# A change to a kernel

A Trainium2 kernel in raw Bass. Each change is traced through the code before it is run; then its result is given, and at the end why.

## The inputs

From the reference program:

~~~python
kernel_name = 'mk_decoder_postln_d2_seqx_r8_e2c3ec'
~~~

The reference program's inputs, by name, type and shape:

~~~text
x: float32 [8, 100, 128]
ctx_1024: float32 [8, 1444, 128]
L0_attn_in_proj_w: float32 [512, 128]
L0_attn_conv_w: float32 [256, 4]
L0_attn_conv_b: float32 [256]
L0_attn_x_proj_w: float32 [40, 256]
L0_attn_dt_proj_w: float32 [256, 8]
L0_attn_dt_proj_b: float32 [256]
L0_attn_A_log: float32 [256, 16]
L0_attn_D: float32 [256]
L0_attn_conv_wb: float32 [256, 4]
L0_attn_conv_bb: float32 [256]
L0_attn_x_proj_wb: float32 [40, 256]
L0_attn_dt_proj_wb: float32 [256, 8]
L0_attn_dt_proj_bb: float32 [256]
L0_attn_A_b_log: float32 [256, 16]
L0_attn_D_b: float32 [256]
L0_attn_out_proj_w: float32 [128, 256]
L0_xattn_Wq: float32 [128, 128]
L0_xattn_bq: float32 [128]
L0_xattn_Wk: float32 [128, 128]
L0_xattn_bk: float32 [128]
L0_xattn_Wv: float32 [128, 128]
L0_xattn_bv: float32 [128]
L0_xattn_Wo: float32 [128, 128]
L0_xattn_bo: float32 [128]
L0_ffn_w_freq_real: float32 [128, 128]
L0_ffn_w_freq_imag: float32 [128, 128]
L0_ffn_bias: float32 [128]
L1_attn_Wq: float32 [128, 128]
L1_attn_bq: float32 [128]
L1_attn_Wk: float32 [128, 32]
L1_attn_bk: float32 [32]
L1_attn_Wv: float32 [128, 32]
L1_attn_bv: float32 [32]
L1_attn_Wo: float32 [128, 128]
L1_attn_bo: float32 [128]
L1_xattn_Wq: float32 [128, 512]
L1_xattn_Wk: float32 [128, 512]
L1_xattn_Wv: float32 [128, 512]
L1_xattn_Wo: float32 [512, 128]
L1_xattn_bo: float32 [128]
L1_ffn_router_prob: float32 [4, 256, 4]
L1_ffn_norm_w: float32 [128]
L1_ffn_norm_b: float32 [128]
L1_ffn_q_w: float32 [128, 128]
L1_ffn_q_b: float32 [128]
L1_ffn_k_w: float32 [128, 128]
L1_ffn_k_b: float32 [128]
L1_ffn_v_w: float32 [128, 128]
L1_ffn_v_b: float32 [128]
L1_ffn_o_w: float32 [128, 128]
L1_ffn_o_b: float32 [128]
~~~

## The kernel

This version passes the check below. Parts that the changes do not touch are left out, as marked.

~~~python
from contextlib import ExitStack
import numpy as np
import concourse.bass as bass
from concourse import mybir
F32 = mybir.dt.float32
BF16 = mybir.dt.bfloat16
ALU = mybir.AluOpType
ACT = mybir.ActivationFunctionType
X_AXIS = mybir.AxisListType.X
D = 128
B, L = 8, 100
T = B * L
HT = T // 2
S = 1444
NST, DR, NC = 16, 8, 4
KT = 12
# ... lines 17 to 22 stand in the diff
TERMS = [(0, 0), (0, 1), (0, 2), (1, 0), (1, 1), (2, 0)]
def build(nc, a):
    with ExitStack() as ctx:
        def sb(name, shape, dt=F32):
            return ctx.enter_context(nc.sbuf_tensor(name, shape, dt))
        def sem(name):
            return ctx.enter_context(nc.semaphore(name))
        X_ = [sb("x_even", [128, T]), sb("x_odd", [128, T])]
        X = [x[:, :] for x in X_]
# ... lines 32 to 34 left out
        CT = [sb("ctxT0", [128, S]), sb("ctxT1", [128, S])]
        wts = {}
# ... lines 37 to 41 left out
        PS = ctx.enter_context(nc.psum_tensor("ps", [128, 8, 512], F32))
        def carve(at):
            pos = [at]
            def f32(n):
                pos[0] += n
                assert pos[0] <= ARENA_W, pos[0]
                return arena[:, pos[0] - n:pos[0]]
            def b16(n):
                return f32((n + 1) // 2).bitcast(BF16)
            return f32, b16
# ... lines 52 to 55 left out
        ld = {g: sem("ld_" + g) for g in LOADS}
        z_ready, mean_ready, cent_ready, sq_ready = sem("z_ready"), sem("mean_ready"), sem("cent_ready"), sem("sq_ready")
        var_ready, ln_ready, rstd_ready, x_ready = sem("var_ready"), sem("ln_ready"), sem("rstd_ready"), sem("x_ready")
        op_done = sem("op_done")
        out_stored = sem("out_stored")
        ctx_ld = [sem("ctx_loaded0"), sem("ctx_loaded1")]
        def pe_ln(n, src, ready, count):
            for j in range(2):
                nc.tensor.wait_ge(ready, count + j + 1)
# ... lines 65 to 68 left out
        def dve_ln(n, src, dst, ready):
            for j in range(2):
                nc.vector.wait_ge(mean_ready, 2 * (n - 1) + j + 1)
                nc.vector.tensor_tensor(half(CEN, j), half(src, j), PS[:, j, 0:HT], ALU.subtract).then_inc(cent_ready, 1)
            for j in range(2):
                nc.vector.wait_ge(rstd_ready, 2 * (n - 1) + j + 1)
                nc.vector.tensor_tensor(half(dst, j), half(CEN, j), half(SQ, j), ALU.mult).then_inc(ready, 1)
        def act_ln(k):
# ... lines 77 to 79 left out
            for j in range(2):
                nc.scalar.wait_ge(var_ready, 2 * (k - 1) + j + 1)
                nc.scalar.activation(half(SQ, j), PS[:, 2 + j, 0:HT], ACT.Ln, bias=wts["eps"][:, 0:1]).then_inc(ln_ready, 1)
# ... lines 83 to 93 left out
        def pe_x(k):
            nc.tensor.wait_ge(x_ready, 2 * k)
        f32, b16 = carve(0)
# ... lines 97 to 123 left out
        inproj, xp_ready, pads, sz_ready = sem("inproj"), sem("xp_ready"), sem("pads_zero"), sem("sz_ready")
        tap0, conv_dve, u_ready = sem("tap0"), sem("conv_dve"), sem("u_ready")
        xproj, bc_hi, bc_r1, bc_mid, bc_ready, dtr_ready = sem("xproj"), sem("bc_hi"), sem("bc_r1"), sem("bc_mid"), sem("bc_ready"), sem("dtr_ready")
        dtproj, sp_act, relu_ready, dt_ready, dtu_ready = sem("dtproj"), sem("sp_act"), sem("relu_ready"), sem("dt_ready"), sem("dtu_ready")
        sel_ready, aexp, aneg, diag_ready = sem("sel_ready"), sem("aexp"), sem("aneg"), sem("diag_ready")
        dec_zeroed, b_copied = sem("dec_zeroed"), sem("b_copied")
        dec_ready, win_ready, scanned, g_ready = sem("dec_ready"), sem("win_ready"), sem("scanned"), sem("g_ready")
        b_ready, c_ready, y_added, yz_ready = sem("b_bcast"), sem("c_bcast"), sem("y_added"), sem("yz_ready")
        def pe_mamba():
            nc.tensor.wait_ge(ld["mamba"], 16 * LOADS["mamba"])
            for e in range(4):
                for j in range(2):
                    m = nc.tensor.matmul(PS[:, 2 * e + j, 0:HT], wts["w_in"][:, e * 128:(e + 1) * 128], half(X[0], j), start=True, stop=True)
# ... lines 137 to 143 left out
                        m = nc.tensor.matmul(PS[:, 2 * d + j, 0:HT], wts["w_xp"][:, d, h, :], half(U[d][h], j), start=(h == 0), stop=(h == 1))
# ... lines 145 to 163 left out
            def bcast(bank, which, d, done):
                for j in range(2):
                    m = nc.tensor.matmul(PS[:, bank + j, 0:HT], which, BC[d][:, j * HT:(j + 1) * HT], start=True, stop=True)
                m.then_inc(done, 1)
# ... lines 168 to 172 left out
                    m = nc.tensor.matmul(PS[:, 4 + 2 * h + j, 0:HT], wts["ident"][:, :], half(G[h], j), start=False, stop=last, skip_group_check=True)
# ... lines 174 to 203 left out
        def tap(d, h, k):
            at = k if d == 0 else 2 * (NC - 1) - k
# ... lines 206 to 208 left out
        def act_mamba():
            nc.scalar.wait_ge(ld["mamba"], 16 * LOADS["mamba"])
# ... lines 211 to 220 left out
            for d in range(2):
                for h in range(2):
                    nc.scalar.activation(by_batch(CACC[d][h]), tap(d, h, 0), ACT.Identity,
                                         bias=wts["conv_b"][:, 2 * d + h:2 * d + h + 1], scale=wts["conv_w"][:, 4 * (2 * d + h):4 * (2 * d + h) + 1]).then_inc(tap0, 1)
            nc.scalar.activation(SEL, wts["sel32"][:, :].unsqueeze(2).broadcast_to([128, 2 * NST, 128]), ACT.Copy).then_inc(sel_ready, 1)
# ... lines 226 to 231 left out
            for d in range(2):
                nc.scalar.wait_ge(xproj, d + 1)
                nc.scalar.activation(two(BC[d]), PS[:, 2 * d:2 * d + 2, 0:HT], ACT.Copy).then_inc(bc_hi, 1)
                nc.scalar.activation(two(DTR[d])[32:32 + DR], PS[32:32 + DR, 2 * d:2 * d + 2, 0:HT], ACT.Copy).then_inc(dtr_ready, 1)
            for d in range(2):
                for h in range(2):
# ... lines 238 to 240 left out
                    nc.scalar.activation(two(v), PS[:, 4 + 2 * h:6 + 2 * h, 0:HT], ACT.Abs, bias=wts["dt_b"][:, n:n + 1]).then_inc(sp_act, 1)
# ... lines 242 to 244 left out
                    nc.scalar.activation(v, v, ACT.Ln, bias=wts["one"][:, 0:1]).then_inc(sp_act, 1)
            nc.scalar.wait_ge(aneg, 1)
            def copy_b(m_, k):
# ... lines 248 to 250 left out
                nc.scalar.activation(two(BSB[k]), PS[:, 0:2, 0:HT], ACT.Copy).then_inc(b_copied, 1)
            def decay(n, d, k, copy):
                m_ = n + d * NST
                cols = (1, L) if d == 0 else (0, L - 1)
                for h in range(2):
                    nc.scalar.wait_ge(scanned, 2 * m_ + h + 3)
                    nc.scalar.activation(by_batch(DEC[d][h])[:, :, cols[0]:cols[1]], by_batch(DT[d][h])[:, :, cols[0]:cols[1]], ACT.Exp,
                                         scale=ANEG[:, bass.ds(n + (2 * d + h) * NST, 1)]).then_inc(dec_ready, 1)
# ... lines 259 to 270 left out
        def pool_mamba():
            nc.gpsimd.wait_ge(dtu_ready, 4)
            for d in range(2):
                with nc.gpsimd.Fori(0, NST // 2) as pair:
                    for k in range(2):
                        m_ = pair * 2 + (k + d * NST)
                        nc.gpsimd.wait_ge(b_copied, m_ + 1)
                        for h in range(2):
                            nc.gpsimd.wait_ge(scanned, 2 * m_ + h + 1)
                            nc.gpsimd.tensor_tensor(WIN[k][h], DTU[d][h], BSB[k], ALU.mult).then_inc(win_ready, 1)
        def dve_mamba():
# ... lines 282 to 286 left out
            nc.vector.wait_ge(ld["mamba"], 16 * LOADS["mamba"])
            for d in range(2):
                for h in range(2):
                    nc.vector.tensor_scalar(DIAG[d][h], wts["ident"][:, :], wts["d_skip"][:, 2 * d + h:2 * d + h + 1], None, ALU.mult).then_inc(diag_ready, 1)
            for d in range(2):
                for h in range(2):
                    n = 2 * d + h
                    nc.vector.wait_ge(tap0, n + 1)
                    for k in range(1, NC):
# ... lines 296 to 298 left out
                        nc.vector.scalar_tensor_tensor(out=c, in0=tap(d, h, k), scalar=wts["conv_w"][:, 4 * n + k:4 * n + k + 1],
                                                       in1=c, op0=ALU.mult, op1=ALU.add).then_inc(conv_dve, 1)
            nc.vector.wait_ge(aexp, 1)
            nc.vector.tensor_scalar(ANEG, ANEG, -1.0, None, ALU.mult).then_inc(aneg, 1)
            for d in range(2):
# ... lines 304 to 307 left out
                nc.vector.tensor_tensor(two(R1)[64:128], PS[64:128, 2 * d:2 * d + 2, 0:HT], two(BC[d])[64:128], ALU.subtract).then_inc(bc_r1, 1)
# ... lines 309 to 311 left out
                nc.vector.tensor_tensor(BC[d][96:128], R1[96:128], BC[d][96:128], ALU.subtract).then_inc(bc_ready, 1)
            for d in range(2):
                for h in range(2):
# ... lines 315 to 321 left out
                    nc.vector.tensor_tensor(DTU[d][h], DT[d][h], U[d][h], ALU.mult).then_inc(dtu_ready, 1)
            for d in range(2):
                with nc.vector.Fori(0, NST // 2) as pair:
                    for k in range(2):
                        m_ = pair * 2 + (k + d * NST)
                        for h in range(2):
# ... lines 328 to 330 left out
                            if d == 0:
                                i = nc.vector.tensor_tensor_scan(H[h], DEC[d][h], WIN[k][h], 0.0, ALU.mult, ALU.add)
                            else:
                                i = nc.vector.tensor_tensor_scan(H[h][:, ::-1], DEC[d][h][:, ::-1], WIN[k][h][:, ::-1], 0.0, ALU.mult, ALU.add)
                            i.then_inc(scanned, 1)
                        nc.vector.wait_ge(c_ready, m_ + 1)
                        for h in range(2):
                            nc.vector.wait_ge(y_added, 2 * m_ + h + 1)
                            nc.vector.wait_ge(scanned, 2 * m_ + h + 5)
                            nc.vector.tensor_tensor(two(G[h]), two(H[h]), PS[:, 2:4, 0:HT], ALU.mult).then_inc(g_ready, 1)
            nc.vector.wait_ge(y_added, 2 + 4 * NST)
            nc.vector.wait_ge(sz_ready, 2)
            for h in range(2):
                nc.vector.tensor_tensor(two(YZ[h]), two(SZ[h]), PS[:, 4 + 2 * h:6 + 2 * h, 0:HT], ALU.mult).then_inc(yz_ready, 1)
            dve_residual(1, None)
        f32, b16 = carve(0)
        KST = [b16(8 * S).rearrange("p (g n) -> p g n", g=8) for _ in range(2)]
# ... lines 348 to 365 stand in the diff
        PRO = 5
# ... lines 367 to 375 stand in the diff
        mx_mm, mx_read, mxc_ready, mt_mm = sem("mx_mm"), sem("mx_read"), sem("mxc_ready"), sem("mt_mm")
        den_mm, rd_ready, accn_ready = sem("den_mm"), sem("rd_ready"), sem("accn_ready")
        def job(name, b, more):
            bank, turn = JOBS[more][name]
            return bank, b * 4 + (PRO + 1 + turn)
# ... lines 381 to 387 stand in the diff
                    body(pair * 2 + u, u, 2)
            body(B - 2, 0, 1)
            body(B - 1, 1, 0)
        def waits(engine, *pairs):
            for _, n in pairs:
                if not isinstance(n, int):
# ... lines 394 to 396 left out
        def own_register(engine, value):
            if isinstance(value, int):
# ... lines 399 to 402 left out
        def loads_until(b, u, n):
            return (b - u) * (n // 2) + n
        def pe_k(c, u, bank, free):
            at, n = KC[c]
            nc.tensor.wait_ge(job_free[bank], free)
            nc.tensor.matmul(PS[:, 6 + bank, 0:n], wts["l0_wk"][:, :], CT[u][:, at:at + n], start=True, stop=True).then_inc(k_mm, 1)
        def pe_v(c, u, bank, free):
            nc.tensor.wait_ge(job_free[bank], free)
            for i in range(4):
                n = rows(4 * c + i)
                at = (4 * c + i) * 128
# ... lines 414 to 431 stand in the diff
            for j in range(2):
                nc.tensor.matmul(PS[:, 4 + j, 0:HT], wts["l0_wq"][:, :], half(X[1], j), start=True, stop=True).then_inc(q_mm, 1)
            n = 0
            for b in range(2):
                nc.tensor.wait_ge(ctx_ld[b], 16)
# ... lines 437 to 449 stand in the diff
                nc.tensor.wait_ge(exp_done, b * UNITS + (4 * kt + 4 + 3))
                for p in range(8):
                    r, j = p // 4, p % 4
                    m = nc.tensor.matmul(PS[32 * j:32 * j + 32, 5, 2 * L * r:2 * L * (r + 1)], VA[u][:, kt, p, :], PT[kt % 2][:, p * 2 * L:(p + 1) * 2 * L],
                                         start=(kt == 0 and r == 0), stop=(kt == KT - 1), skip_group_check=True)
                m.then_inc(pt_free, 1)
            def body(b, u, more):
# ... lines 457 to 465 stand in the diff
                        for i in range(2):
                            p = 2 * g + i
                            m = nc.tensor.matmul(PS[0:n, unit % 3, i * 2 * L:(i + 1) * 2 * L], KST[u][0:97, p, kt * 128:kt * 128 + n], QS[u][0:97, p * 2 * L:(p + 1) * 2 * L],
                                                 start=(i == 0), stop=True, skip_group_check=True)
                        m.then_inc(unit_done, 1)
                        if more:
                            for _ in range(max_units(kt, g)):
                                pe_max(nxt, 1 - u, following)
# ... lines 474 to 476 left out
                    if more and kt in V_AT:
                        pe_v(V_AT.index(kt), 1 - u, *job(f"V{V_AT.index(kt)}", b, more))
                    if more == 2 and kt in K_AT:
                        if kt == K_AT[0]:
# ... lines 481 to 487 stand in the diff
                nc.tensor.wait_ge(job_free[bank], free)
                nc.tensor.matmul(PS[:, 6 + bank, 0:HT], wts["seld"][:, :], AS, start=True, stop=True).then_inc(den_mm, 1)
            steps(nc.tensor, body)
            pe_out(ACC0, wts["l0_wo"], accn_ready, B + 1, 4)
        def ctx_count(b, u):
            return loads_until(b, u, 16)
        def pe_out(acc, w, ready, count, n):
            nc.tensor.wait_ge(ready, count)
            for j in range(2):
# ... lines 497 to 510 stand in the diff
                nc.scalar.activation(half(QP[0], j), half(Q32, j), ACT.Copy).then_inc(q_hi, 1)
# ... lines 512 to 521 stand in the diff
                    nc.scalar.wait_ge(pt_free, b * KT + kt + 1)
                    for g in range(4):
                        unit = 4 * kt + g
# ... lines 525 to 536 stand in the diff
                nc.scalar.activation(RD, PS[:, 6 + bank, 0:HT], ACT.Ln).then_inc(job_free[bank], 1)
# ... lines 538 to 544 stand in the diff
            nc.gpsimd.wait_ge(job_free[bank], free + 1)
# ... lines 546 to 570 stand in the diff
        def dve_vev(c, u, b, bank):
            nc.vector.wait_ge(v_mm, b * 3 + c + 1)
            bias = wts["l0_bv"][:, :].rearrange("p (g n) -> p g n", g=8)
            last = c == 2
            for i in range(4):
                n = rows(4 * c + i)
# ... lines 577 to 590 stand in the diff
                nc.vector.wait_ge(q_mm, j + 1)
                nc.vector.tensor_scalar(half(Q32, j), PS[:, 4 + j, 0:HT], wts["l0_bq"][:, 0:1], DH0, ALU.add, ALU.mult).then_inc(q_cut, 1)
            nc.vector.wait_ge(q_hi, 2)
            nc.vector.wait_ge(q_cut, 2)
            nc.vector.tensor_tensor(QR, Q32, QP[0], ALU.subtract).then_inc(q_cut, 1)
            nc.vector.wait_ge(q_cut, 3)
# ... lines 597 to 615 stand in the diff
                    if more:
                        for g in range(4):
                            for _ in range(max_units(kt, g)):
                                dve_max(nxt, b + 1)
# ... lines 620 to 627 stand in the diff
            steps(nc.vector, body)
            dve_residual(2, wts["l0_bo"][:, 0:1])
        def sp_queries(dst, done, b):
            for t, (pq, _) in enumerate(TERMS):
                for s in range(2):
                    r0 = 16 * t + 8 * s
                    nc.sync.dma_start(dst[r0:r0 + 8, :].rearrange("d (p s q) -> d p s q", p=8, s=2)[:, :, s, :],
                                      a["q_parts"][pq].rearrange("(p s d) n -> s d p n", s=2, d=8)[s][:, :, bass.ds(b * L, L)]).then_inc(done, 16)
        def sp_kstore(c, kb, u, after=()):
            at, n = KC[c]
# ... lines 638 to 644 stand in the diff
            for t, (_, pk) in enumerate(TERMS):
                nc.sync.dma_start(KST[u][16 * t:16 * t + 16, :, at:at + n],
# ... lines 647 to 678 stand in the diff
                        sp_kload(c, b + 2, u)
                if more:
                    sp_mrow(b + 1, 1 - u, job("M", b, more))
                if more == 2:
                    sp_kstore(2, b + 2, u, [(unit_done, b * UNITS + UNITS)])
                    sp_kload(2, b + 2, u)
            steps(nc.sync, body)
        f32, _ = carve(STAGE5_HIGH + 6 * 1024)
        PT_F, QT_F, MIX = f32(128), f32(128), f32(128)
        ft_mm, ft_ev = sem("ft_mm"), sem("ft_ev")
# ... lines 689 to 707 left out
        SMALL_SEMS = {s: sem("small_" + s) for s in (
# ... lines 709 to 743 left out
        def pe_small(q):
# ... lines 745 to 768 left out
            def body(b, u, more):
                for r in range(q.R):
# ... lines 771 to 774 left out
                        m = nc.tensor.transpose(PS[0:L, 4 + h // 4, h % 4 * L:(h % 4 + 1) * L], q.SS[par][0:L, h * L:(h + 1) * L], wts["ident"][0:L, 0:L])
# ... lines 776 to 785 left out
                    for g in range(groups):
                        j, c = g % 4, g // 4
                        at = (4 * r + g) * 32
# ... lines 789 to 801 left out
        def dve_small(q):
            s = q.s
            nc.vector.wait_ge(s["qk_mm"], q.before("qk_mm") + 1)
            nc.vector.tensor_scalar(two(q.QF), PS[:, 0:2, 0:HT], wts[q.w + "bq"][:, 0:1], q.scale, ALU.add, ALU.mult).then_inc(s["q_ready"], 1)
            nc.vector.memset(q.VA, 0.0).then_inc(s["va_zero"], 1)
            nc.vector.wait_ge(s["va_zero"], q.before("va_zero") + 1)
            nc.vector.memset(q.VA[:, :, :, 16:17], 1.0).then_inc(s["va_one"], 1)
            bias = wts[q.w + "bv"][0:L, :].rearrange("p (g n) -> p g n", g=8)
# ... lines 810 to 814 left out
            def maxima(i, par):
# ... lines 816 to 818 left out
                nc.vector.tensor_reduce(nm, sc, X_AXIS, ALU.max).then_inc(s["max_ready"], 1)
                nc.vector.wait_ge(s["max_ready"], q.before("max_ready") + i + 1)
                nc.vector.wait_ge(s["t_mm"], q.before("t_mm") + i + 1)
                nc.vector.tensor_tensor(q.SS[par][0:L, :].rearrange("p (j h n) -> p j h n", j=2, h=4), sc,
                                        nm.unsqueeze(3).broadcast_to([L, 2, 4, L]), ALU.subtract).then_inc(s["subtracted"], 1)
# ... lines 824 to 834 left out
        def act_small(q):
            s = q.s
            nc.scalar.wait_ge(s["qk_mm"], q.before("qk_mm") + 2)
            nc.scalar.activation(two(q.KF), PS[:, 2:4, 0:HT], ACT.Identity, bias=wts[q.w + "bk"][:, 0:1]).then_inc(s["k_ready"], 1)
# ... lines 839 to 843 left out
            def body(b, u, more):
                for r in range(q.R):
# ... lines 846 to 848 left out
                    nc.scalar.activation(two(q.PT[par][0:L, :]), PS[0:L, 4:6, 0:HT], ACT.Copy).then_inc(s["pt_ready"], 1)
# ... lines 850 to 857 left out
        def pool_small(q):
            s = q.s
            nc.gpsimd.wait_ge(x_ready, q.arena_free)
# ... lines 861 to 893 left out
        f32, b16 = carve(0)
# ... lines 895 to 905 left out
        f32, _ = carve(STAGE5_HIGH)
# ... lines 907 to 928 left out
        def pe_max5(unit, u, b):
            c, h = unit // 8, unit % 8
            at, n = KC[c]
# ... lines 932 to 939 left out
            nc.tensor.transpose(PS[0:8, 6, 0:L], MXC5[0:L, 0:8], wts["ident"][0:L, 0:L]).then_inc(mt5_mm, 1)
# ... lines 941 to 991 left out
        def act_xattn5():
# ... lines 993 to 997 left out
            def turned(b):
# ... lines 999 to 1033 left out
        def dve_xattn5():
            nc.vector.wait_ge(x_ready, 8)
# ... lines 1036 to 1047 left out
            def maximum(unit, b):
                c, h = unit // 8, unit % 8
                nc.vector.wait_ge(mx5_mm, b * U5 + unit + 1)
                nc.vector.tensor_reduce(MX5[0:L, h, c:c + 1], PS[0:L, 2 + unit % 2, 0:KC[c][1]], X_AXIS, ALU.max).then_inc(mx5_read, 1)
            def maxc(b):
# ... lines 1053 to 1055 left out
                nc.vector.tensor_reduce(MXC5[0:L, 0:8], MX5[0:L, :, :], X_AXIS, ALU.max, negate=True).then_inc(mxc5, 1)
# ... lines 1057 to 1074 left out
        def sp_context(b, u):
            nc.sync.dma_start(QB5[u], QPJ[:, bass.ds(b * (8 * L), 8 * L)]).then_inc(qb5_ld[u], 16)
            nc.sync.dma_start(CT[u][:, :], a["ctx_t"][bass.ds(b, 1)].rearrange("b p n -> (b p) n")).then_inc(c5_ld[u], 16)
            flat = a["ctx"].rearrange("b s d -> (b s) d")
            nc.sync.dma_start(CN[u][:, 0:KT - 1, :], flat[bass.ds(b * S, 128 * (KT - 1)), :].rearrange("(t p) d -> p t d", p=128)).then_inc(cn_ld[u], 16)
            nc.sync.dma_start(CN[u][0:KLAST, KT - 1, :], flat[bass.ds(b * S + 128 * (KT - 1), KLAST), :]).then_inc(cn_ld[u], 16)
# ... lines 1081 to 1094 left out
        xn_core, xn_ready, x_twice = sem("xn_core"), sem("xn_ready"), sem("x_twice")
# ... lines 1096 to 1103 left out
        def dve_expert_input():
            for e in range(4):
                if e == 0:
                    nc.vector.wait_ge(xn_core, 2)
                nc.vector.tensor_scalar(by_expert(XN, e), by_expert(CEN, e), wts["f_nw"][:, e:e + 1], wts["f_nb"][:, e:e + 1], ALU.mult, ALU.add).then_inc(xn_ready, 1)
# ... lines 1109 to 1116 left out
        def dve_twice_x():
            nc.vector.tensor_scalar(Z, X[1], 2.0, None, ALU.mult).then_inc(x_twice, 1)
# ... lines 1119 to 1128 left out
        def _(sp):
            for s, n in [(scanned, 4), (g_ready, 2), (exp_done, 3), (pt_free, 2), (acc_free, 1), (mx_read, 2), (accn_ready, 1), (job_free[0], 1), (job_free[1], 1),
                         (exp5, 2), (pv5, 2), (ds5, 2), (mx5_read, 2), (co5, 1), (ln5, 1), (den5, 1)]:
                sp.sem_inc(s, n)
            for s, n in SMALL_CREDITS.items():
                sp.sem_inc(SMALL_SEMS[s], n)
            sp.dma_start(X[0], a["x_t"]).then_inc(ld["mamba"], 16)
# ... lines 1136 to 1143 left out
            sp.wait_ge(x_ready, 4)
# ... lines 1145 to 1149 left out
            for j in range(2):
                sp.wait_ge(x_ready, 10 + j + 1)
# ... lines 1152 to 1173 left out
        def _(dve):
# ... lines 1175 to 1177 left out
            dve_ln(2, Z, X[0], x_ready)
            dve_fourier_matrix()
            dve_residual(3, wts["ft_b"][:, 0:1])
            dve_ln(3, Z, X[1], x_ready)
            dve_small(gqa)
            dve_residual(4, wts["g_bo"][:, 0:1])
            dve_ln(4, Z, X[0], x_ready)
            dve_products5()
            dve_xattn5()
            dve_ln(5, Z, X[1], x_ready)
# ... lines 1188 to 1192 left out
            dve_ln(7, Z, X[0], x_ready)
# ... lines 1194 to 1210 left out
            pool_xattn0()
            pool_small(gqa)
            pool_xattn5()
            pool_small(mha)
# ... lines 1215 to 1221 stand in the diff
    "l0_wv": ("l0x", (128, 128)), "l0_bv": ("l0x", (128, 128)), "l0_wo": ("l0x", (128, 4, 128)), "l0_bo": ("l0x", (128, 1)),
    "ft_wr": ("late", (128, 128)), "ft_wi": ("late", (128, 128)), "ft_c": ("late", (128, 128)), "ft_s": ("late", (128, 128)),
    "ft_ns": ("late", (128, 128)), "ft_cd": ("late", (128, 128)), "ft_nsd": ("late", (128, 128)), "ft_b": ("late", (128, 1)),
    "g_wq": ("late", (128, 128)), "g_bq": ("late", (128, 1)), "g_wk": ("late", (128, 128)), "g_bk": ("late", (128, 1)),
# ... lines 1226 to 1231 left out
MAMBA_ONLY = ("w_in", "w_xp", "w_dt", "w_out")
LOADS = {g: sum(x[0] == g for x in W_RESIDENT.values()) + (g == "mamba") for g in ("mamba", "l0x", "late")}
def layout(i):
    import numpy as np
    f = np.float32
    g = {k: np.asarray(v) for k, v in i.items()}
# ... lines 1238 to 1242 left out
    o["ident"] = np.eye(128, dtype=f)
    o["ones_d"] = np.full((128, 128), 1.0 / D, f)
    o["ones"] = np.ones((128, 128), f)
    o["eps"] = np.full((128, 1), EPS, f)
    o["one"] = np.ones((128, 1), f)
    sel = np.zeros((128, 32), f)
# ... lines 1249 to 1254 stand in the diff
    o["seld"] = seld
    ang = 2 * np.pi * ((np.arange(D)[:, None] * np.arange(D)[None, :]) % D) / D
    c, s = np.cos(ang), np.sin(ang)
    o["ft_c"], o["ft_s"], o["ft_ns"], o["ft_cd"], o["ft_nsd"] = (v.astype(f) for v in (c, s, -s, c / D, -s / D))
    L0 = lambda n: g["L0_attn_" + n]
    o["w_in"] = L0("in_proj_w").T
    two_halves = lambda v, w: np.stack([v, w]).reshape(2, 2, 128, -1).transpose(2, 0, 1, 3)
    o["conv_w"] = two_halves(L0("conv_w"), L0("conv_wb")).reshape(128, 16)
    o["conv_b"] = two_halves(L0("conv_b"), L0("conv_bb")).reshape(128, 4)
# ... lines 1264 to 1266 left out
    w = np.zeros((128, 2, 2, 128), f)
    wd = np.zeros((128, 2, 256), f)
# ... lines 1269 to 1274 left out
    o["w_xp"], o["w_dt"] = w, wd
    o["w_out"] = L0("out_proj_w").T.reshape(2, 128, 128).transpose(1, 0, 2)
    def masked(wo, hd):
        n = 16 // hd
        r = np.zeros((128, 2 * n, 128), f)
# ... lines 1280 to 1286 left out
    o["l0_bq"], o["l0_bk"], o["l0_bo"] = col(X0("bq")), col(X0("bk")), col(X0("bo"))
    o["l0_bv"] = np.broadcast_to(X0("bv"), (128, 128))
# ... lines 1289 to 1315 left out
def kernel(**inputs):
# ... lines 1317 to 1322 left out
    a["k_parts"] = nc.dram_tensor("k_parts", (2, 3, 128, S), BF16, kind="Internal").ap()
    a["q_parts"] = nc.dram_tensor("q_parts", (3, 128, T), BF16, kind="Internal").ap()
# ... lines 1325 to 1327 left out
~~~

## The check

Each version is built for the chip and then run in the instruction-level simulator with its race detector on. The run must end, and the outputs must be finite and agree with the reference within bounds. A version can fail by a data race, a semaphore race, a deadlock, NaN or inf, wrong values, a read of memory that it has not written, or a refusal by the build. The simulator fills memory that was never written with NaN and refuses most reads of bytes that still belong to an earlier tile.

## Change 1, to the kernel above

~~~diff
--- before.py
+++ after.py
@@ -17,6 +17,7 @@
 KC = [(0, 512), (512, 512), (1024, 420)]
 KLAST = S - 128 * (KT - 1)
 EPS = 1e-5
+TWO_ONES = float(np.array([0x3F803F80], np.uint32).view(np.float32)[0])
 CHUNK = 512
 STAGE5_HIGH = 25000
 SHIFTED = 96
@@ -348,18 +349,23 @@
         VA = [f32(KT * 256).rearrange("p (t g n) -> p t g n", t=KT, g=8) for _ in range(2)]
         PT = [f32(16 * L) for _ in range(2)]
         K32, KR = f32(S), f32(S)
-        KP = [b16(S) for _ in range(3)]
+        KH = [b16(S) for _ in range(2)]
+        KP = [None, b16(S), b16(S)]
         QM = [b16(16 * L) for _ in range(2)]
         QS = [b16(16 * L) for _ in range(2)]
+        ONE_ROW = b16(S)
         Q32, QR = f32(T), f32(T)
         QP = [b16(T) for _ in range(3)]
         ACC0 = f32(4 * T).rearrange("p (i n) -> p i n", i=4)
         AS, RD = f32(HT), f32(HT)
-        MX, MXC = f32(16 * 3).rearrange("p (h c) -> p h c", c=3), f32(16)
-        MB = b16(L)
+        TILES = -(-16 * L // 128)
+        TLAST = 16 * L - 128 * (TILES - 1)
+        MX, MXC = f32(TILES * 3).rearrange("p (t c) -> p t c", c=3), f32(TILES)
+        MB = b16(128)
         DH0 = 8.0 ** -0.5
         QDMA = 16 * 2 * len(TERMS)
         UNITS = 4 * KT
+        MAXU = 3 * TILES
         JOBS = {2: dict(V0=(0, 0), V1=(1, 0), V2=(0, 1), K0=(1, 1), K1=(0, 2), K2=(1, 2), M=(0, 3), D=(1, 3)),
                 1: dict(V0=(0, 0), V1=(1, 0), V2=(0, 1), M=(1, 1), D=(0, 2)),
                 0: dict(D=(1, -2))}
@@ -367,9 +373,10 @@
         V_AT, K_AT, M_AT, MAX_KT = (0, 1, 2), (3, 4, 5), 10, 10
         q_mm, q_cut, q_hi, qp_st, qs_zero = sem("q_mm"), sem("q_cut"), sem("q_hi"), sem("q_parts_stored"), sem("stack_zero")
         qs_ld, mrow_ld = sem("qs_loaded"), sem("mrow_loaded")
-        qm_ld = [sem("qm_loaded0"), sem("qm_loaded1")]
+        qm_ready, run_max, ones_ld = sem("qm_ready"), sem("run_max"), sem("ones_loaded")
         kp_st = [sem(f"kp_stored{c}") for c in range(3)]
         kst_ld = [[sem(f"kst_loaded{u}_{c}") for c in range(3)] for u in range(2)]
+        k_high, one_row = sem("k_high"), sem("one_row")
         k_mm, k_full, k_cut, v_mm, va_init = sem("k_mm"), sem("k_full"), sem("k_cut"), sem("v_mm"), sem("va_init")
         job_free = [sem("job_free0"), sem("job_free1")]
         unit_done, exp_done, pt_free, acc_free = sem("unit_done"), sem("exp_done"), sem("pt_free"), sem("acc_free")
@@ -381,7 +388,7 @@
         def rows(kt):
             return 128 if kt < KT - 1 else KLAST
         def max_units(kt, g):
-            return (1 if kt < MAX_KT else 0) + (1 if g == 3 and kt < UNITS - 4 * MAX_KT else 0)
+            return 1 if 4 * kt + g < MAXU and kt < MAX_KT else 0
         def steps(engine, body):
             with engine.Fori(0, B // 2 - 1) as pair:
                 for u in range(2):
@@ -414,18 +421,19 @@
                 m = nc.tensor.matmul(PS[0:n, 6 + bank, i * 128:i * 128 + 128], CT[u][:, at:at + n], wts["l0_wv"][:, :], start=True, stop=True)
             m.then_inc(v_mm, 1)
         def pe_max(unit, u, b):
-            c, h = unit // 16, unit % 16
+            t, c = unit // 3, unit % 3
             at, n = KC[c]
-            if h == 0:
-                nc.tensor.wait_ge(kst_ld[u][c], loads_until(b, u, 96))
+            m = 128 if t < TILES - 1 else TLAST
+            if unit < 3:
+                nc.tensor.wait_ge(k_high, b * 3 + c + 1)
             if unit == 0:
-                nc.tensor.wait_ge(qm_ld[u], loads_until(b, u, QDMA))
-            nc.tensor.wait_ge(mx_read, b * UNITS + unit + 1)
-            nc.tensor.matmul(PS[0:L, 3 + unit % 2, 0:n], QM[u][0:96, h * L:(h + 1) * L], KST[u][0:96, h // 2, at:at + n], start=True, stop=True).then_inc(mx_mm, 1)
-        def pe_mt(b, bank, free, count, ready, done):
-            nc.tensor.wait_ge(ready, b + 1)
+                nc.tensor.wait_ge(qm_ready, b + 1)
+            nc.tensor.wait_ge(mx_read, b * MAXU + unit + 1)
+            nc.tensor.matmul(PS[0:m, 3 + unit % 2, 0:n], QM[u][:, t * 128:t * 128 + m], KH[u][:, at:at + n], start=True, stop=True).then_inc(mx_mm, 1)
+        def pe_mt(b, bank, free):
+            nc.tensor.wait_ge(mxc_ready, b + 1)
             nc.tensor.wait_ge(job_free[bank], free)
-            nc.tensor.transpose(PS[0:count, 6 + bank, 0:L], MXC[0:L, 0:count], wts["ident"][0:L, 0:L]).then_inc(done, 1)
+            nc.tensor.transpose(PS[0:TILES, 6 + bank, 0:128], MXC, wts["ident"][:, :]).then_inc(mt_mm, 1)
         def pe_xattn0():
             pe_x(1)
             nc.tensor.wait_ge(ld["l0x"], 16 * LOADS["l0x"])
@@ -437,13 +445,15 @@
                 for c in range(3):
                     pe_k(c, b, n % 2, n // 2 + 1)
                     n += 1
+            nc.tensor.wait_ge(q_cut, 2)
+            for unit in range(MAXU):
+                pe_max(unit, 0, 0)
+            pe_mt(0, n % 2, n // 2 + 1)
+            n += 1
             for c in range(3):
                 pe_v(c, 0, n % 2, n // 2 + 1)
                 n += 1
-            nc.tensor.wait_ge(q_cut, 2)
-            for unit in range(UNITS):
-                pe_max(unit, 0, 0)
-            pe_mt(0, n % 2, n // 2 + 1, 16, mxc_ready, mt_mm)
+            nc.tensor.wait_ge(ones_ld, 32)
             def pv(b, u, kt):
                 if kt == 0:
                     nc.tensor.wait_ge(acc_free, b + 1)
@@ -457,9 +467,11 @@
                 nxt = 0
                 following = own_register(nc.tensor, b + 1)
                 nc.tensor.wait_ge(qs_ld, b * QDMA + QDMA)
-                nc.tensor.wait_ge(mrow_ld, b * 16 + 16)
+                nc.tensor.wait_ge(mrow_ld, b * 32 + 32)
                 for kt in range(KT):
                     n = rows(kt)
+                    if kt % 4 == 0:
+                        nc.tensor.wait_ge(kst_ld[u][kt // 4], loads_until(b, u, 96))
                     for g in range(4):
                         unit = 4 * kt + g
                         nc.tensor.wait_ge(exp_done, b * UNITS + unit + 1)
@@ -481,7 +493,7 @@
                             nc.tensor.wait_ge(ctx_ld[u], ctx_count(b, u) + 16)
                         pe_k(K_AT.index(kt), u, *job(f"K{K_AT.index(kt)}", b, more))
                     if more and kt == M_AT:
-                        pe_mt(b + 1, *job("M", b, more), 16, mxc_ready, mt_mm)
+                        pe_mt(b + 1, *job("M", b, more))
                 pv(b, u, KT - 1)
                 bank, free = job("D", b, more)
                 nc.tensor.wait_ge(acc_free, b + 2)
@@ -497,14 +509,15 @@
                 for i in range(n):
                     m = nc.tensor.matmul(PS[:, 4 + j, 0:HT], w[:, i, :], acc[:, i, j * HT:(j + 1) * HT], start=(i == 0), stop=(i == n - 1))
                 m.then_inc(op_done, 1)
-        def act_kev(c, kb, bank, free):
+        def act_kev(c, kb, u, bank, free):
             at, n = KC[c]
             nc.scalar.wait_ge(k_mm, kb * 3 + c + 1)
             if not isinstance(kb, int) or kb > 0:
                 nc.scalar.wait_ge(kp_st[c], kb * 48)
                 nc.scalar.wait_ge(k_cut, kb * 9 - 9 + 3 * c + 3)
             nc.scalar.activation(K32[:, at:at + n], PS[:, 6 + bank, 0:n], ACT.Identity, bias=wts["l0_bk"][:, 0:1]).then_inc(k_full, 1)
-            nc.scalar.activation(KP[0][:, at:at + n], PS[:, 6 + bank, 0:n], ACT.Identity, bias=wts["l0_bk"][:, 0:1]).then_inc(job_free[bank], 1)
+            nc.scalar.activation(KH[u][:, at:at + n], PS[:, 6 + bank, 0:n], ACT.Identity, bias=wts["l0_bk"][:, 0:1]).then_inc(job_free[bank], 1)
+            nc.scalar.sem_inc(k_high, 1)
         def act_xattn0():
             for j in range(2):
                 nc.scalar.wait_ge(q_cut, j + 1)
@@ -512,10 +525,10 @@
             n = 0
             for b in range(2):
                 for c in range(3):
-                    act_kev(c, b, n % 2, 0)
+                    act_kev(c, b, b, n % 2, 0)
                     n += 1
             nc.scalar.wait_ge(mt_mm, 1)
-            nc.scalar.activation(MB[0:16, :], PS[0:16, 7, 0:L], ACT.Copy).then_inc(job_free[1], 1)
+            nc.scalar.activation(MB[0:TILES, :], PS[0:TILES, 6, 0:128], ACT.Copy).then_inc(job_free[0], 1)
             def body(b, u, more):
                 for kt in range(KT):
                     n = rows(kt)
@@ -525,12 +538,12 @@
                         nc.scalar.wait_ge(unit_done, b * UNITS + unit + 1)
                         nc.scalar.activation(PT[kt % 2][0:n, g * HT:(g + 1) * HT], PS[0:n, unit % 3, 0:HT], ACT.Exp).then_inc(exp_done, 1)
                     if more == 2 and kt in K_AT:
-                        act_kev(K_AT.index(kt), b + 2, *job(f"K{K_AT.index(kt)}", b, more))
+                        act_kev(K_AT.index(kt), b + 2, u, *job(f"K{K_AT.index(kt)}", b, more))
                     if more and kt == M_AT:
                         bank, free = job("M", b, more)
                         nc.scalar.wait_ge(mt_mm, b + 2)
-                        nc.scalar.wait_ge(mrow_ld, b * 16 + 16)
-                        nc.scalar.activation(MB[0:16, :], PS[0:16, 6 + bank, 0:L], ACT.Copy).then_inc(job_free[bank], 1)
+                        nc.scalar.wait_ge(mrow_ld, b * 32 + 32)
+                        nc.scalar.activation(MB[0:TILES, :], PS[0:TILES, 6 + bank, 0:128], ACT.Copy).then_inc(job_free[bank], 1)
                 bank, free = job("D", b, more)
                 nc.scalar.wait_ge(den_mm, b + 1)
                 nc.scalar.wait_ge(accn_ready, b + 1)
@@ -538,7 +551,7 @@
                 nc.scalar.wait_ge(job_free[bank], free + 1)
                 nc.scalar.activation(RD, RD, ACT.Exp, scale=-1.0).then_inc(rd_ready, 1)
             steps(nc.scalar, body)
-        def pool_kcut(c, kb, bank, free):
+        def pool_kcut(c, kb, u, bank, free):
             at, n = KC[c]
             sl = slice(at, at + n)
             nc.gpsimd.wait_ge(k_full, kb * 3 + c + 1)
@@ -546,25 +559,28 @@
             if not isinstance(kb, int) or kb > 0:
                 nc.gpsimd.wait_ge(kp_st[c], kb * 48)
                 nc.gpsimd.wait_ge(k_cut, kb * 9 - 9 + 3 * c + 3)
-            nc.gpsimd.tensor_tensor(KR[:, sl], K32[:, sl], KP[0][:, sl], ALU.subtract).then_inc(k_cut, 1)
-            nc.gpsimd.tensor_tensor(KP[1][:, sl], K32[:, sl], KP[0][:, sl], ALU.subtract).then_inc(k_cut, 1)
+            nc.gpsimd.tensor_tensor(KR[:, sl], K32[:, sl], KH[u][:, sl], ALU.subtract).then_inc(k_cut, 1)
+            nc.gpsimd.tensor_tensor(KP[1][:, sl], K32[:, sl], KH[u][:, sl], ALU.subtract).then_inc(k_cut, 1)
             nc.gpsimd.wait_ge(k_cut, kb * 9 + 3 * c + 2)
             nc.gpsimd.tensor_tensor(KP[2][:, sl], KR[:, sl], KP[1][:, sl], ALU.subtract).then_inc(k_cut, 1)
         def pool_xattn0():
-            nc.gpsimd.wait_ge(x_ready, 2)
-            for u in range(2):
-                nc.gpsimd.memset(QM[u][0:96, :].bitcast(F32), 0.0).then_inc(qs_zero, 1)
-            for u in range(2):
-                nc.gpsimd.memset(QS[u][0:96, :].bitcast(F32), 0.0).then_inc(qs_zero, 1)
+            def block_queries(b, u):
+                nc.gpsimd.tensor_tensor(QM[u].rearrange("p (h n) -> p h n", h=16), QP[0][:, bass.ds(b * L, L)].unsqueeze(1).broadcast_to([128, 16, L]),
+                                        wts["of_head"][:, :].unsqueeze(2).broadcast_to([128, 16, L]), ALU.mult).then_inc(qm_ready, 1)
+            nc.gpsimd.wait_ge(q_hi, 2)
+            block_queries(0, 0)
             n = 0
             for b in range(2):
                 for c in range(3):
-                    pool_kcut(c, b, n % 2, n // 2 + 1)
+                    pool_kcut(c, b, b, n % 2, n // 2 + 1)
                     n += 1
+            block_queries(1, 1)
             def body(b, u, more):
                 if more == 2:
+                    nc.gpsimd.wait_ge(mx_mm, b * MAXU + MAXU)
+                    block_queries(b + 2, u)
                     for c in range(3):
-                        pool_kcut(c, b + 2, *job(f"K{c}", b, more))
+                        pool_kcut(c, b + 2, u, *job(f"K{c}", b, more))
                 nc.gpsimd.wait_ge(rd_ready, b + 1)
                 nc.gpsimd.tensor_tensor(ACC0[:, :, bass.ds(b * L, L)], AS.rearrange("p (i n) -> p i n", i=4), RD.rearrange("p (i n) -> p i n", i=4), ALU.mult).then_inc(accn_ready, 1)
             steps(nc.gpsimd, body)
@@ -577,14 +593,15 @@
                 m = nc.vector.tensor_tensor(VA[u][0:n, 4 * c + i, :, 0:16], PS[0:n, 6 + bank, i * 128:i * 128 + 128].rearrange("p (g n) -> p g n", g=8), bias[0:n], ALU.add)
             m.then_inc(job_free[bank], 1)
         def dve_max(unit, b):
-            c, h = unit // 16, unit % 16
-            nc.vector.wait_ge(mx_mm, b * UNITS + unit + 1)
-            nc.vector.tensor_reduce(MX[0:L, h, c:c + 1], PS[0:L, 3 + unit % 2, 0:KC[c][1]], X_AXIS, ALU.max).then_inc(mx_read, 1)
-        def dve_maxc(b, m, count, units, read, turned, ready):
-            nc.vector.wait_ge(read, b * units + units + 2)
-            if not isinstance(b, int) or b > 0:
-                nc.vector.wait_ge(turned, b)
-            nc.vector.tensor_reduce(m, MX[0:L, 0:count, :], X_AXIS, ALU.max, negate=True).then_inc(ready, 1)
+            t, c = unit // 3, unit % 3
+            m = 128 if t < TILES - 1 else TLAST
+            nc.vector.wait_ge(mx_mm, b * MAXU + unit + 1)
+            nc.vector.tensor_reduce(MX[0:m, t, c:c + 1], PS[0:m, 3 + unit % 2, 0:KC[c][1]], X_AXIS, ALU.max).then_inc(mx_read, 1)
+            if unit == MAXU - 1:
+                nc.vector.wait_ge(mx_read, b * MAXU + MAXU + 2)
+                if not isinstance(b, int) or b > 0:
+                    nc.vector.wait_ge(mt_mm, b)
+                nc.vector.tensor_reduce(MXC, MX, X_AXIS, ALU.max, negate=True).then_inc(mxc_ready, 1)
         def dve_xattn0():
             nc.vector.wait_ge(ld["l0x"], 16 * LOADS["l0x"])
             for j in range(2):
@@ -597,19 +614,22 @@
             nc.vector.tensor_copy(QP[1], QR).then_inc(q_cut, 1)
             nc.vector.wait_ge(q_cut, 4)
             nc.vector.tensor_tensor(QP[2], QR, QP[1], ALU.subtract).then_inc(q_cut, 1)
-            for u in range(2):
-                nc.vector.memset(KST[u][96:97, :, :], 1.0).then_inc(va_init, 1)
-                nc.vector.memset(VA[u], 0.0).then_inc(va_init, 1)
-            nc.vector.wait_ge(va_init, 4)
+            nc.vector.memset(ONE_ROW[0:1, :].bitcast(F32), TWO_ONES).then_inc(one_row, 1)
+            nc.vector.memset(MX, 0.0).then_inc(va_init, 1)
+            nc.vector.memset(QS[0][0:96, :].bitcast(F32), 0.0).then_inc(qs_zero, 1)
+            nc.vector.memset(VA[0], 0.0).then_inc(va_init, 1)
+            nc.vector.memset(QS[1][0:96, :].bitcast(F32), 0.0).then_inc(qs_zero, 1)
+            nc.vector.wait_ge(va_init, 2)
+            for unit in range(MAXU):
+                dve_max(unit, 0)
+            nc.vector.memset(VA[1], 0.0).then_inc(va_init, 1)
+            nc.vector.wait_ge(va_init, 3)
             for u in range(2):
                 nc.vector.memset(VA[u][:, 0:KT - 1, :, 16:17], 1.0).then_inc(va_init, 1)
                 nc.vector.memset(VA[u][0:KLAST, KT - 1, :, 16:17], 1.0).then_inc(va_init, 1)
-            nc.vector.wait_ge(va_init, 8)
+            nc.vector.wait_ge(va_init, 7)
             for c in range(3):
-                dve_vev(c, 0, 0, c % 2)
-            for unit in range(UNITS):
-                dve_max(unit, 0)
-            dve_maxc(0, MXC[0:L, 0:16], 16, UNITS, mx_read, mt_mm, mxc_ready)
+                dve_vev(c, 0, 0, (7 + c) % 2)
             def body(b, u, more):
                 nxt = 0
                 for kt in range(KT):
@@ -620,8 +640,6 @@
                                 nxt += 1
                         if kt in V_AT:
                             dve_vev(V_AT.index(kt), 1 - u, b + 1, job(f"V{V_AT.index(kt)}", b, more)[0])
-                        if kt == MAX_KT - 1:
-                            dve_maxc(b + 1, MXC[0:L, 0:16], 16, UNITS, mx_read, mt_mm, mxc_ready)
                 nc.vector.wait_ge(pt_free, b * KT + (KT + 2))
                 nc.vector.wait_ge(accn_ready, b + 1)
                 nc.vector.tensor_copy(AS, PS[:, 5, 0:HT]).then_inc(acc_free, 1)
@@ -638,7 +656,7 @@
             again = [(kst_ld[u][c], loads_until(kb, u, 96) - 96)] if not isinstance(kb, int) or kb > 1 else []
             waits(nc.sync, *after, (k_cut, kb * 9 + 3 * c + 3), *again)
             for i in range(3):
-                nc.sync.dma_start(a["k_parts"][u, i, :, at:at + n], KP[i][:, at:at + n]).then_inc(kp_st[c], 16)
+                nc.sync.dma_start(a["k_parts"][u, i, :, at:at + n], (KP[i] if i else KH[u])[:, at:at + n]).then_inc(kp_st[c], 16)
         def sp_kload(c, kb, u):
             at, n = KC[c]
             nc.sync.wait_ge(kp_st[c], kb * 48 + 48)
@@ -647,32 +665,33 @@
                                   a["k_parts"][u, pk, :, at:at + n].rearrange("(p i) n -> i p n", i=16)).then_inc(kst_ld[u][c], 16)
         def sp_mrow(b, u, free):
             nc.sync.wait_ge(job_free[free[0]], free[1] + 1)
-            nc.sync.dma_start(QS[u][96:97, :], MB[0:16, :]).then_inc(mrow_ld, 16)
+            nc.sync.dma_start(QS[u][96:97, 0:128 * (TILES - 1)], MB[0:TILES - 1, :]).then_inc(mrow_ld, 16)
+            nc.sync.dma_start(QS[u][96:97, 128 * (TILES - 1):16 * L], MB[TILES - 1:TILES, 0:TLAST]).then_inc(mrow_ld, 16)
         def sp_ctx(b, u):
             nc.sync.dma_start(CT[u][:, :], a["ctx_t"][bass.ds(b, 1)].rearrange("b p n -> (b p) n")).then_inc(ctx_ld[u], 16)
         def sp_xattn0():
             nc.sync.wait_ge(x_ready, 2)
+            nc.sync.wait_ge(one_row, 1)
+            for u in range(2):
+                nc.sync.dma_start(KST[u][96:97, :, :], ONE_ROW[0:1, :].unsqueeze(1).broadcast_to([1, 8, S])).then_inc(ones_ld, 16)
+            nc.sync.wait_ge(q_cut, 5)
+            for i in range(3):
+                nc.sync.dma_start(a["q_parts"][i], QP[i]).then_inc(qp_st, 16)
+            nc.sync.wait_ge(qp_st, 48)
+            nc.sync.wait_ge(qs_zero, 2)
+            sp_queries(QS[0], qs_ld, 0)
             for b in range(2):
                 for c in range(3):
                     sp_kstore(c, b, b)
                     sp_kload(c, b, b)
-            nc.sync.wait_ge(q_cut, 5)
-            for i in range(3):
-                nc.sync.dma_start(a["q_parts"][i], QP[i]).then_inc(qp_st, 16)
-            nc.sync.wait_ge(qp_st, 48)
-            nc.sync.wait_ge(qs_zero, 4)
-            sp_queries(QM[0], qm_ld[0], 0)
-            sp_queries(QS[0], qs_ld, 0)
-            sp_queries(QM[1], qm_ld[1], 1)
-            sp_mrow(0, 0, (1, 5))
+                if b == 0:
+                    sp_mrow(0, 0, (0, 4))
             def body(b, u, more):
                 if more:
                     nc.sync.wait_ge(unit_done, b * UNITS + 1)
+                    if more == 2:
+                        sp_ctx(b + 2, u)
                     sp_queries(QS[1 - u], qs_ld, b + 1)
-                if more == 2:
-                    nc.sync.wait_ge(mx_mm, b * UNITS + (UNITS + 1))
-                    sp_queries(QM[u], qm_ld[u], b + 2)
-                    sp_ctx(b + 2, u)
                 for c in range(2):
                     if more == 2:
                         sp_kstore(c, b + 2, u, [(unit_done, b * UNITS + 16 * (c + 1))])
@@ -1215,7 +1234,7 @@
 W_RESIDENT = {
     "ident": ("mamba", (128, 128)), "ones_d": ("mamba", (128, 128)), "ones": ("mamba", (128, 128)), "seld": ("mamba", (128, 128)),
     "eps": ("mamba", (128, 1)), "one": ("mamba", (128, 1)), "sel32": ("mamba", (128, 32)),
-    "w_in": ("mamba", (128, 512)), "conv_w": ("mamba", (128, 16)), "conv_b": ("mamba", (128, 4)), "w_xp": ("mamba", (128, 2, 2, 128)),
+    "of_head": ("mamba", (128, 16)), "w_in": ("mamba", (128, 512)), "conv_w": ("mamba", (128, 16)), "conv_b": ("mamba", (128, 4)), "w_xp": ("mamba", (128, 2, 2, 128)),
     "w_dt": ("mamba", (128, 2, 256)), "dt_b": ("mamba", (128, 4)), "a_log": ("mamba", (128, 64)), "d_skip": ("mamba", (128, 4)),
     "w_out": ("mamba", (128, 2, 128)),
     "l0_wq": ("l0x", (128, 128)), "l0_bq": ("l0x", (128, 1)), "l0_wk": ("l0x", (128, 128)), "l0_bk": ("l0x", (128, 1)),
@@ -1249,6 +1268,7 @@
     for r in (0, 64, 96):
         sel[r:r + 32] = np.eye(32, dtype=f)
     o["sel32"] = sel
+    o["of_head"] = np.repeat(np.eye(16, dtype=f), 8, axis=0)
     seld = np.zeros((128, 128), f)
     for j in range(4):
         seld[32 * j + 16, 32 * j:32 * j + 32] = 1.0
~~~

### Trace

**Step 1. Inventory, in diff order.**
- `TWO_ONES`: constant, bit pattern 0x3F803F80.
- Carve: `KH` (two slots) replaces `KP[0]`. `ONE_ROW` is new. `MX`, `MXC` and `MB` are resized around `TILES`, `TLAST`, `MAXU`.
- Semaphores: `qm_ld` goes; `qm_ready`, `run_max`, `ones_ld`, `k_high`, `one_row` come.
- `max_units`: one unit per slot below `MAXU`.
- `pe_max`: packed tiles, `QM` × `KH`, banks 3 and 4. `pe_mt`: 128×13 transpose.
- PE prologue: maxima and transpose move before V; `ones_ld` wait. PE body: `mrow_ld` by 32, `kst_ld` wait per four kt.
- `act_kev`: writes `KH[u]`, separate `sem_inc(k_high)`. ACT copies 13 rows to `MB`, prologue bank 6.
- Pool: `kcut` reads `KH[u]`; `block_queries` builds `QM`; its memsets go.
- DVE: `dve_max` with the final reduce folded in; new memsets; `dve_vev` banks `(7 + c) % 2`.
- SP: `kstore` from `KH`, `mrow` in two DMAs, ones rows by DMA, prologue and `sp_ctx` reordered.
- Weights: `of_head` (128,16), group mamba.

**Step 2. Sizes and arena.** TILES = ceil(1600/128) = 13, TLAST = 64, MAXU = 39. From position 0, in fp32 words: KST 11552, VA 17696, PT 20896, K32/KR 23784, KH 25228, KP 26672, QM 28272, QS 29872, ONE_ROW 30594, Q32/QR 32194, QP 33394, ACC0 36594, AS/RD 37394, maxima buffers 37510. The old end was 36064. `ARENA_W` is in a left-out line, so the assertion cannot be evaluated; growth is 1446 words, 5784 bytes. `PT_F` at 31144 now lies over Q32/QR instead of QP; `dve_fourier_matrix()` comes after `dve_ln(2, ...)`, when both are dead.

**Step 3. Is `k_high` a completion signal?** `nc.scalar.sem_inc(k_high, 1)` is a sequencer instruction. The Trainium skill (PSUM page) says such an increment can fire while the earlier engine instruction is in flight. So `k_high` does not order PE's read of `KH`. Does something else? The activation itself increments `job_free[bank]`.
Prologue: K jobs n=0..5. `pe_k` n=4 waits job_free[0] ≥ 3, credit 1 plus n=0 and n=2. n=5 waits job_free[1] ≥ 3, so n=1 and n=3. All of KH[0] has landed before `pe_max(0, 0, 0)`. For KH[1], n=4 is covered by `pe_mt` (job_free[0] ≥ 4) and n=5 by `pe_v` n=7 (job_free[1] ≥ 4), both before body 0.
Body b, more=2: K0 is bank 1 turn 1, K1 bank 0 turn 2, K2 bank 1 turn 2. M waits bank 0 at turn 3, D bank 1 at turn 3. Both waits precede the next body's maxima. Every read is ordered by `job_free`; the weak semaphore is redundant.

**Step 4. May `KH[u]` be overwritten by batch b+2?** Readers for batch b are PE (body b-1), Pool and SP. `act_kev` waits `k_mm` of the `pe_k` issued after those maxima, and matmuls complete in program order. `kp_st[c] ≥ kb*48` covers stores; `k_cut` through batch b+1 covers Pool. Ordered.

**Step 5. MAXU is odd: does the bank alternation break?** Unit 38 uses bank 3 and the next batch's unit 0 uses bank 3 too. Its wait, `mx_read ≥ b*39 + 1` with credit 2, guarantees only 39b-1 reads, so unit 38's read could be open. However, PE passes `wait_ge(mxc_ready, b + 1)` in `pe_mt` between the two, and DVE's reduce waited `mx_read ≥ b*39 + 41`, all 39 reads. `pe_mt` separates every pair of batches, in the prologue and at kt 10. No collision. Inside a batch, unit k waits for unit k-2's read. Unit 1 on bank 4 against the query projection: `q_cut ≥ 2` precedes.

**Step 6. Maxima counts.** kt 0..9 give slots 0..39; 39 are used and the last is skipped, on PE and DVE alike. M_AT = 10 follows. `mt_mm ≥ b` keeps MXC until its transpose is done; batch 0 skips it. MX tile 12 rows 64..127 come from `memset(MX, 0.0)`, complete through `va_init ≥ 2`. The transpose input [128,13] with a 128×128 identity gives [13,128], fp32, within one bank.

**Step 7. Do columns agree?** QM column h*100+q holds head h, from `np.repeat(eye(16), 8)`, matching partition p // 8. MB[t, j] is flat 128t+j; QS row 96 takes 12×128 = 1536, then 64, total 1600, and QS column p*200+s*100+q is the same order. The maximum uses only bf16 high parts; it is a shift common to numerator and denominator, so a small error cancels.

**Step 8. QM producer.** Pool waits `q_hi ≥ 2`; `of_head` was loaded under ld mamba, which DVE awaited before `dtu_ready`. Operands are in SBUF, and the bf16 result is exact for factors 0 and 1. Reuse: `mx_mm ≥ b*39+39` is batches 0..b. `qm_ready` reaches 1, 2, then b+3 in body b; PE wants b+2 in body b. Good.

**Step 9. Ones row.** ONE_ROW is 722 words of 0x3F803F80, so 1444 bf16 ones. SP waits `one_row`, two DMAs fill KST row 96, and PE waits `ones_ld ≥ 32` before bodies. Loads touch rows 0..95 only.

**Step 10. Is there a prologue deadlock?** SP needs `q_cut` 5 and `qs_zero` 2; DVE issues both before `dve_max`. SP then stores K batch 0 once Pool cuts it; `kp_st` releases ACT for kb=1, so PE passes n=5. PE maxima feed DVE, MXC, `mt_mm`, and ACT's copy brings job_free[0] to 5. SP waits `(0, 4)`, that is 5, after the batch 0 stores. Credits plus n=0,2,4,6 = 5; n=8 itself waits for 5. V jobs n=7,8,9 use banks 1,0,1, matching `(7 + c) % 2`. Both banks end at 6 = PRO+1. Pool's kb=1 cuts need only `kp_st`. No cycle.

**Step 11. VA and va_init.** MX, VA[0] give 2, VA[1] 3, four ones memsets 7; the waits are 2, 3, 7.

**Step 12. Moved K waits.** kt 0, 4, 8 wait chunks 0, 1, 2, covering columns 0–511, 512–1023, 1024–1443. Values 96, then 192 for b=u+2. SP's reload waits `unit_done` 16(c+1) in body b, after PE's own wait.

**Step 13. mrow and ctx.** `mrow_ld` is 32 per batch. Batch b+1's DMAs need ACT's copy, which waits b*32+32, so no early fill. `sp_ctx(b+2, u)` after `unit_done ≥ b*48+1`: K and V matmuls of batch b were issued earlier and complete in order. Query rows keep the same wait.

**Step 14. Weighing.** No ordering or value fault was found. The riskiest access is PE's read of `KH`, closed by `nc.tensor.wait_ge(job_free[bank], free)` rather than by `k_high`. The residue is the unseen arena width and semaphore total. The forecast is a pass.

Verdict before the run: it passes the check (chance of passing: 80 in 100).

### Result

The version passed the check.

## Why change 1 passed

A near version deadlocked:

~~~text
DeadlockException: Deadlock detected!
simulate(): machine quiescent with 34 timeline(s) still parked — deadlock:
  core 0 I-186: parked on SemWait { wait: SyncWait { sync_type: semaphore, id: 174, ant_name: Some("job_free1"), wait_mode: sem_ge_imm, wait_value: Some(6), wait_reg: None }, receive_overhead_ns: 0 }
  core 0 I-4640: parked on SemWait { wait: SyncWait { sync_type: semaphore, id: 179, ant_name: Some("mx_mm"), wait_mode: sem_ge_imm, wait_value: Some(1), wait_reg: None }, receive_overhead_ns: 7 }
[cut]
~~~

From that version to this one:

~~~diff
--- before.py
+++ after.py
@@ -446,11 +446,12 @@
                     pe_k(c, b, n % 2, n // 2 + 1)
                     n += 1
-            for c in range(3):
-                pe_v(c, 0, n % 2, n // 2 + 1)
-                n += 1
             nc.tensor.wait_ge(q_cut, 2)
             for unit in range(MAXU):
                 pe_max(unit, 0, 0)
             pe_mt(0, n % 2, n // 2 + 1)
+            n += 1
+            for c in range(3):
+                pe_v(c, 0, n % 2, n // 2 + 1)
+                n += 1
             nc.tensor.wait_ge(ones_ld, 32)
             def pv(b, u, kt):
@@ -528,5 +529,5 @@
                     n += 1
             nc.scalar.wait_ge(mt_mm, 1)
-            nc.scalar.activation(MB[0:TILES, :], PS[0:TILES, 7, 0:128], ACT.Copy).then_inc(job_free[1], 1)
+            nc.scalar.activation(MB[0:TILES, :], PS[0:TILES, 6, 0:128], ACT.Copy).then_inc(job_free[0], 1)
             def body(b, u, more):
                 for kt in range(KT):
@@ -629,5 +630,5 @@
             nc.vector.wait_ge(va_init, 7)
             for c in range(3):
-                dve_vev(c, 0, 0, c % 2)
+                dve_vev(c, 0, 0, (7 + c) % 2)
             def body(b, u, more):
                 nxt = 0
@@ -685,5 +686,5 @@
                     sp_kload(c, b, b)
                 if b == 0:
-                    sp_mrow(0, 0, (1, 5))
+                    sp_mrow(0, 0, (0, 4))
             def body(b, u, more):
                 if more:
~~~

The easiest place to break is the prologue, where PE and DVE must take V work and maxima in compatible orders. DVE runs `dve_max` before `dve_vev`, so PE must issue its maxima before it needs a V bank emptied.

In the passing version, `pe_max` and `pe_mt` precede the `pe_v` loop. The transpose takes n=6 on bank 0. V takes n=7, 8, 9. ACT's copy raises `job_free[0]` to 5, which admits n=8.

In the near version V takes n=6, 7, 8. The third `pe_v` waits for `job_free[0]` at 5, but credit 1 plus n=0, 2, 4 gives only 4. The missing increment is the `dve_vev` of n=6, and DVE is still before it, waiting for a maximum. The message prints that side: `mx_mm` parked at 1. `job_free1` parked at 6 matches SP's `sp_mrow(0, 0, (1, 5))`, a likely victim. PE's own wait is likely in the cut part.

The rule comes from the code: each engine's stream is taken in order, so a producer may not wait for an evacuation that its consumer reaches only after the producer's later work. The other three changed places follow the new numbering: ACT's bank 6, `(7 + c) % 2`, and `(0, 4)`.

The trace in hindsight. The forecast was right. Step 10 decided it: it counted `job_free[0]` to 5 and found the V jobs on banks 1, 0, 1, each released in turn. One phrase there is false: "Pool's kb=1 cuts need only `kp_st`". The printed code also waits for `k_full`, `job_free[bank]` at `free + 1` and `k_cut`; ACT's evacuations and Pool's own earlier cuts supply these, so no cycle arises. Step 3 rightly rests the `KH` reads on `job_free` and not on the `sem_inc`. Step 2 left the arena width open because the line is left out; the pass settles that it fits, and the semaphore total too. What a chip does was not run.

To carry over. When maxima and other jobs sharing two banks are reordered on the producing engine or the consuming one, list both orders and count each bank's semaphore up to the first wait whose increment lies behind the other engine's pending work. Then recheck every bank index and count that used the old numbering.
